# Edge stage: reordering of the ScalarE and TensorE software-pipeline stages, with window bounds loaded earlier

A Trainium2 kernel in raw Bass, reviewed for correctness before it was run.

## The reference

~~~python
import numpy as np
import jax
import jax.numpy as jnp
def _softmax(x, axis=-1):
    return jax.nn.softmax(x, axis=axis)
def _gelu(x):
    return jax.nn.gelu(x, approximate=True)
def _silu(x):
    return jax.nn.silu(x)
def _sigmoid(x):
    return jax.nn.sigmoid(x)
def _layernorm(x, axis=-1, eps=1e-05):
    m = jnp.mean(x, axis=axis, keepdims=True)
    v = jnp.var(x, axis=axis, keepdims=True)
    return (x - m) / jnp.sqrt(v + eps)
def _scatter_add(tgt, idx, src, axis=0):
    return tgt.at[idx].add(src)
def _segment_sum(src, seg, n):
    return jax.ops.segment_sum(src, seg, n)
kernel_name = 'mk_gnn_preln_d2_gnn_r8_1e467a'
def setup_inputs(seed: int=0):
    np.random.seed(seed)
    _w = jnp.asarray
    def _rec_inputs():
        import jax
        import jax.numpy as jnp
        _gk = jax.random.key(seed)
        x = -0.0003713 + 1 * jax.random.normal(jax.random.fold_in(_gk, 1), (6250, 256), jnp.float32)
        _s = jax.random.randint(jax.random.fold_in(_gk, 2), (100000,), 0, 6250, jnp.int32)
        _d = jax.random.randint(jax.random.fold_in(_gk, 3), (100000,), 0, 6250, jnp.int32)
        _loop = jnp.arange(6250, dtype=jnp.int32)
        src = jnp.concatenate([_s, _d, _loop])
        dst = jnp.concatenate([_d, _s, _loop])
        _o = jnp.argsort(dst, stable=True)
        src = src[_o]
        dst = dst[_o]
        edge_attr_2 = jax.random.uniform(jax.random.fold_in(_gk, 12), (206250, 2), jnp.float32, 0.0, 1)
        edge_attr_64 = -9.77346e-05 + 0.999888 * jax.random.normal(jax.random.fold_in(_gk, 13), (206250, 64), jnp.float32)
        return (x, src, dst, edge_attr_2, edge_attr_64)
    x, src, dst, edge_attr_2, edge_attr_64 = _rec_inputs()
    def _L0_gnn_setup():
        import jax, jax.numpy as jnp
        import numpy as np
        N, E = (6250, 100000)
        IN_FEATS, EDGE_FEATS = (256, 64)
        H, F = (8, 32)
        LRELU_SLOPE = 0.01
        key = jax.random.key(seed)
        ks = jax.random.split(key, 9)
        return {'h': jax.random.normal(ks[0], (N, IN_FEATS), jnp.float32), 'edge_features': jax.random.normal(ks[1], (E, EDGE_FEATS), jnp.float32), 'src': jax.random.randint(ks[2], (E,), 0, N, jnp.int32), 'dst': jax.random.randint(ks[3], (E,), 0, N, jnp.int32), 'W_w': jax.random.normal(ks[4], (IN_FEATS, H * F), jnp.float32) * 0.05, 'We_w': jax.random.normal(ks[5], (EDGE_FEATS, H * F), jnp.float32) * 0.05, 'a_src': jax.random.normal(ks[6], (H, F), jnp.float32) * 0.1, 'a_dst': jax.random.normal(ks[7], (H, F), jnp.float32) * 0.1, 'a_edge': jax.random.normal(ks[8], (H, F), jnp.float32) * 0.1}
    _L0_gnn_all = _L0_gnn_setup()
    _L0_gnn_in = {k: v for k, v in _L0_gnn_all.items() if k in ('W_w', 'We_w', 'a_src', 'a_dst', 'a_edge')}
    del _L0_gnn_all
    def _L1_gnn_setup():
        import jax, jax.numpy as jnp
        import numpy as np
        N_NODES = 12500
        N_EDGES = 200000
        IN_FEATS = 256
        OUT_FEATS = 64
        NUM_HEADS = 4
        key = jax.random.key(seed)
        k_h, k_adj, k_dir, k_wf, k_wr, k_af = jax.random.split(key, 6)
        h = jax.random.normal(k_h, (N_NODES, IN_FEATS), dtype=jnp.float32)
        adj = jax.random.randint(k_adj, (2, N_EDGES), 0, N_NODES, dtype=jnp.int64)
        bit = jax.random.randint(k_dir, (N_EDGES,), 0, 2).astype(jnp.float32)
        direction = jnp.stack([bit, 1.0 - bit], axis=1)
        s_w = float(np.sqrt(6.0 / (IN_FEATS + OUT_FEATS)))
        s_a = float(np.sqrt(6.0 / (NUM_HEADS + OUT_FEATS)))
        W_forward = jax.random.uniform(k_wf, (OUT_FEATS, IN_FEATS), jnp.float32, -s_w, s_w)
        W_reverse = jax.random.uniform(k_wr, (OUT_FEATS, IN_FEATS), jnp.float32, -s_w, s_w)
        attn_forward = jax.random.uniform(k_af, (1, NUM_HEADS, OUT_FEATS), jnp.float32, -s_a, s_a)
        return {'h': h, 'adj': adj, 'direction': direction, 'W_forward': W_forward, 'W_reverse': W_reverse, 'attn_forward': attn_forward}
    _L1_gnn_all = _L1_gnn_setup()
    _L1_gnn_in = {k: v for k, v in _L1_gnn_all.items() if k in ('W_forward', 'W_reverse', 'attn_forward')}
    del _L1_gnn_all
    return {'x': x, 'src': src, 'dst': dst, 'edge_attr_2': edge_attr_2, 'edge_attr_64': edge_attr_64, 'L0_gnn_W_w': _L0_gnn_in['W_w'], 'L0_gnn_We_w': _L0_gnn_in['We_w'], 'L0_gnn_a_src': _L0_gnn_in['a_src'], 'L0_gnn_a_dst': _L0_gnn_in['a_dst'], 'L0_gnn_a_edge': _L0_gnn_in['a_edge'], 'L1_gnn_W_forward': _L1_gnn_in['W_forward'], 'L1_gnn_W_reverse': _L1_gnn_in['W_reverse'], 'L1_gnn_attn_forward': _L1_gnn_in['attn_forward']}
def reference(x, src, dst, edge_attr_2, edge_attr_64, L0_gnn_W_w, L0_gnn_We_w, L0_gnn_a_src, L0_gnn_a_dst, L0_gnn_a_edge, L1_gnn_W_forward, L1_gnn_W_reverse, L1_gnn_attn_forward):
    import jax
    import jax.numpy as jnp
    def _L0_gnn_ref(h, edge_features, src, dst, W_w, We_w, a_src, a_dst, a_edge):
        import jax, jax.numpy as jnp
        import numpy as np
        N, E = (6250, 100000)
        IN_FEATS, EDGE_FEATS = (256, 64)
        H, F = (8, 32)
        LRELU_SLOPE = 0.01
        Wh = (h @ W_w).reshape(-1, H, F)
        We = (edge_features @ We_w).reshape(-1, H, F)
        s = jnp.einsum('ehf,hf->eh', Wh[src], a_src) + jnp.einsum('ehf,hf->eh', Wh[dst], a_dst) + jnp.einsum('ehf,hf->eh', We, a_edge)
        s = jnp.where(s > 0, s, LRELU_SLOPE * s)
        m = jax.ops.segment_max(s, dst, num_segments=N)
        ex = jnp.exp(s - m[dst])
        den = jax.ops.segment_sum(ex, dst, num_segments=N)
        a = ex / den[dst]
        msg = Wh[src] * a[:, :, None]
        h_new = jax.ops.segment_sum(msg, dst, num_segments=N)
        h_new = h_new.reshape(-1, H * F)
        return jax.nn.elu(h_new)
    def _L1_gnn_ref(h, adj, direction, W_forward, W_reverse, attn_forward):
        import jax, jax.numpy as jnp
        import numpy as np
        N_NODES = 12500
        N_EDGES = 200000
        IN_FEATS = 256
        OUT_FEATS = 64
        NUM_HEADS = 4
        N = h.shape[0]
        H = attn_forward.shape[1]
        h_fwd = h @ W_forward.T
        h_rev = h @ W_reverse.T
        src, dst = (adj[0], adj[1])
        messages = h_fwd[src] * direction[:, 0:1] + h_rev[src] * direction[:, 1:2]
        scores = jnp.einsum('ef,hf->eh', messages, attn_forward[0])
        scores = jax.nn.leaky_relu(scores, negative_slope=0.2)
        exp_scores = jnp.exp(scores - scores.max(axis=0, keepdims=True))
        sum_exp = jax.ops.segment_sum(exp_scores, dst, num_segments=N)
        norm = exp_scores / (sum_exp[dst] + 1e-10)
        outs = [jax.ops.segment_sum(messages * norm[:, hd:hd + 1], dst, num_segments=N) for hd in range(H)]
        out = jnp.stack(outs, axis=1)
        return out.reshape(N, -1)
    edge_index = jnp.stack([src, dst])
    h = jnp.maximum(_layernorm(x, axis=-1), 0.0)
    x = x + _L0_gnn_ref(h, edge_attr_64, src, dst, L0_gnn_W_w, L0_gnn_We_w, L0_gnn_a_src, L0_gnn_a_dst, L0_gnn_a_edge)
    h = jnp.maximum(_layernorm(x, axis=-1), 0.0)
    x = x + _L1_gnn_ref(h, edge_index, edge_attr_2, L1_gnn_W_forward, L1_gnn_W_reverse, L1_gnn_attn_forward)
    return x
_drawn_inputs = setup_inputs
def setup_inputs(seed=0):
    import zlib
    import numpy as np
    out = dict(_drawn_inputs(seed))
    spreads = {}
    factors = {'edge_attr_64': 4.866,
     'L0_gnn_We_w': 4.839,
     'L0_gnn_a_src': 2.708,
     'L0_gnn_a_dst': 55.64,
     'L0_gnn_a_edge': 4.706}
    for name, (base, spread) in spreads.items():
        noise = np.random.default_rng([zlib.crc32(name.encode()), seed]).standard_normal(out[name].shape)
        drawn = base * np.exp(spread * noise) if base else spread * noise
        out[name] = jnp.asarray(drawn.astype(out[name].dtype))
    for name, factor in factors.items():
        out[name] = (out[name] * factor).astype(out[name].dtype)
    return out
~~~

## The kernel before

This version passed the check below.

Parts that the change does not touch are left out, as marked.

~~~python
from contextlib import ExitStack
import concourse.bass as bass
from concourse import mybir
F32 = mybir.dt.float32
I32 = mybir.dt.int32
BF16 = mybir.dt.bfloat16
ALU = mybir.AluOpType
ACT = mybir.ActivationFunctionType
AX_X = mybir.AxisListType.X
P = 128
N = 6250
E = 206250
D = 256
EF = 64
EPS = 1e-5
H0, F0 = 8, 32
H1, F1 = 4, 64
RING = 4
J = 14
SB = P * J
KSB = -(-E // SB)
KSB += -KSB % RING
FRONT = KSB * SB - E
assert 0 < FRONT < SB
W = D + 8
W1 = 2 * F1 + 2 * H1
WIN = 64
MAX_WINDOWS = KSB + N // WIN + 1
NROWS = 6400
TILES = N // P
LAST0 = N - P
BIG = 1.0e30
NO_NODE = -1.0
# ... lines 34 to 51 left out
def bank(nc, ctx, name, shape):
# ... lines 53 to 55 left out
    whole = ctx.enter_context(nc.psum_tensor(name, [P, -(-size // 512) * 512], F32))
# ... lines 57 to 66 left out
def edge_tables(nc, src, dst, dst_f, src_pad, acc, adst, keep):
    with ExitStack() as ctx:
        def sb(name, shape, dt=F32):
            return ctx.enter_context(nc.sbuf_tensor(name, shape, dt))
        def sem(name):
            return ctx.enter_context(nc.semaphore(name))
        R = 125
# ... lines 74 to 86 left out
        ends_ps = ctx.enter_context(nc.psum_tensor("et_ends_ps", [P, 2 * KSB], F32))
# ... lines 88 to 189 left out
def node_stage(nc, layer, x, acc0, x1, table, adst, weights, keep):
# ... lines 191 to 194 left out
    CH = TILES // 4
    with ExitStack() as ctx:
        def sb(name, shape, dt=F32):
            return ctx.enter_context(nc.sbuf_tensor(tag + name, shape, dt))
        def sem(name):
            return ctx.enter_context(nc.semaphore(tag + name))
# ... lines 201 to 262 left out
        STORES = 1 if second else 2
# ... lines 264 to 295 left out
        def _(dve):
            V = nc.vector
# ... lines 298 to 448 left out
def edge_stage(nc, layer, table, dst_f, src_pad, attr, adst, acc, keep, gmax, rings):
    first_layer = layer == 0
    H = H0 if first_layer else H1
    TW = W if first_layer else W1
    HJ = H * J
    AF = EF if first_layer else 2
    tag = f"e{layer}_"
    with ExitStack() as ctx:
        def sb(name, shape, dt=F32):
            return ctx.enter_context(nc.sbuf_tensor(tag + name, shape, dt))
        def sem(name):
            return ctx.enter_context(nc.semaphore(tag + name))
# ... lines 461 to 500 left out
        carry_ps = ps("carry_ps", [1, W])
        if first_layer:
            old = sb("old", [P, H])
            both = sb("both", [P, 2, H, J])
# ... lines 505 to 530 left out
        s_pool_setup = sem("pool_setup")
        s_idx, s_dwin, s_att, s_rows = rings
        s_go = sem("slot_granted")
        s_gate = sem("gate")
# ... lines 535 to 550 left out
        s_stored = sem("stored")
        if first_layer:
            s_dstbc = [sem(f"dst_bc_in{b}") for b in range(2)]
            s_adw = sem("adst_win_in")
# ... lines 555 to 568 left out
        SCAN = 11 if first_layer else 17
        MAX = 13 if first_layer else 6
        FRESH = 2 if first_layer else 3
        def over_superblocks(eng, stages):
            def cycle(u, s):
                for lead, fn in stages:
# ... lines 575 to 583 left out
        def use(k, s, ring):
            before = 0 if first_layer else KSB // ring
            return before + (k // ring + 1 if isinstance(k, int) else (k - s) // ring + 1)
        def att_landed(k, s):
            return 16 * use(k, s, RING) + (16 * (layer + 1) if s == 0 else 0)
        def window_bounds(eng, k):
            lo = eng.value_load(keep["win_i"][0:1, bass.ds(k, 1)], min_val=0, max_val=MAX_WINDOWS)
            hi = eng.value_load(keep["win_i"][0:1, bass.ds(k + 1, 1)], min_val=1, max_val=MAX_WINDOWS)
            return lo, hi
        def window_row(eng, base, w, lo):
            return nc.s_assert_within(eng.snap(base + (w - lo) * WIN), 0, NROWS - WIN, skip_runtime_bounds_check_because=
                                      "a window begins at most WIN after its superblock's last destination")
        @block.sync
        def _(sp):
            def load(k, s):
# ... lines 599 to 608 left out
                if isinstance(k, int) and k == 0:
                    p0, j0 = FRONT // J, FRONT % J
                    part = J - j0
                    sp.wait_ge(s_setup, 1)
                    sp.dma_start(att[s][p0:p0 + 1, j0:J, :], attr[0:part, :].unsqueeze(0)).then_inc(s_att[s], 16)
                    sp.dma_start(att[s][p0 + 1:P, :, :], attr[part:SB - FRONT, :].rearrange("(p j) c -> p j c", j=J))\
                      .then_inc(s_att[s], 16)
                else:
                    sp.dma_start(att[s][:], attr[bass.ds(e0 - FRONT, SB), :].rearrange("(p j) c -> p j c", j=J))\
                      .then_inc(s_att[s], 16)
            def load_dst_bc(k, s):
                ge(sp, s_dstbc_used, k - 1)
                b = s % 2
                sp.dma_start(dst_bc[b][:], bc(dst_f[bass.ds(SB * k + 1, SB)], [WIN, SB], 0)).then_inc(s_dstbc[b], 16)
            def first_adst(k, s):
                base = sp.value_load(keep["base_i"][0:1, bass.ds(k, 1)], min_val=0, max_val=N - 1)
                lo, _ = window_bounds(sp, k)
                if not isinstance(k, int) or k > 0:
                    sp.wait_ge(s_adw, (lo + k) * 16)
                sp.dma_start(adst_win[:], adst[bass.ds(base, WIN), :]).then_inc(s_adw, 16)
            def next_adst(k, s):
                base = sp.value_load(keep["base_i"][0:1, bass.ds(k, 1)], min_val=0, max_val=N - 1)
                lo, hi = window_bounds(sp, k)
                with sp.Fori(lo, hi) as w:
                    row = window_row(sp, base, w + 1, lo)
                    sp.wait_ge(s_adw, (w + (k + 1)) * 16)
                    sp.sem_inc(s_gate, 1)
                    sp.wait_ge(s_spread, w + 1)
                    sp.dma_start(adst_win[:], adst[bass.ds(row, WIN), :]).then_inc(s_adw, 16)
            over_superblocks(sp, [(RING, load)] + (
                [(RING, load_dst_bc), (RING - 1, next_adst), (RING, first_adst)] if first_layer else []))
            if first_layer:
                _, hi = window_bounds(sp, KSB - 1)
                sp.wait_ge(s_adw, (hi + KSB) * 16)
                sp.sem_inc(s_gate, 1)
        @block.gpsimd
        def _(pool):
# ... lines 646 to 650 left out
            def gather(k, s):
# ... lines 652 to 654 left out
                for j in range(J):
                    pool.indirect_dma_start(rows[s][:, j, :], None, table[:, :],
                                            bass.IndirectOffsetOnAxis(ap=idx[s][:, j:j + 1], axis=0))\
                        .then_inc(s_rows[s], 16)
            over_superblocks(pool, [(0, gather)])
            if not first_layer:
                pool.wait_ge(s_scan, KSB * SCAN)
                nc.gpsimd.partition_all_reduce(gmax[:], keep["gmax_part"][:], P, bass.bass_isa.ReduceOp.max)\
# ... lines 663 to 665 left out
        def _(dve):
            V = nc.vector
# ... lines 668 to 677 left out
            def scores_and_scans(k, s):
# ... lines 679 to 681 left out
                dve.wait_ge(s_dwin[s], 32 * n)
                if not first_layer:
                    ge(dve, s_fresh, FRESH * (k - 1) + 1)
                c.done(V.tensor_scalar(drel[s][:], dw[:, 0:J + 1], keep["base_f"][:, bass.ds(k, 1)], None, ALU.subtract))
                c.done(V.tensor_copy(last_rel[s][:], keep["last_rel"][:, bass.ds(k, 1)]))
                c.done(V.tensor_scalar(headmask[:], dw[:, 1:J + 1], dw[:, 0:1], -BIG, ALU.not_equal, ALU.mult))
                c.done(V.tensor_scalar(tailmask[:], dw[:, 1:J + 1], dw[:, J + 1:J + 2], -BIG, ALU.not_equal, ALU.mult))
                c.done(V.tensor_tensor(cut[:], dw[:, 1:J + 2], dw[:, 0:J + 1], ALU.not_equal))
                c.after()
                c.done(V.tensor_scalar(link[:, 0:HJ].rearrange("p (h j) -> p h j", h=H)[:, :, 1:J],
                                       bc(cut[:, 1:J], [P, H, J - 1], 1), -BIG, None, ALU.mult))
                c.done(V.tensor_copy(edge_links[:, 0, :], headmask[:, J - 1:J].to_broadcast([P, H])))
                c.done(V.tensor_copy(edge_links[:, 1, :], tailmask[:, 0:1].to_broadcast([P, H])))
                ge(dve, s_z, 2 * k)
                dve.wait_ge(s_rows[s], 16 * J * n)
                if first_layer:
                    dve.wait_ge(s_edge_score, k + 1)
                    c.done(V.tensor_tensor(score[:], rows[s][:, :, D:D + H].rearrange("p j h -> p h j"),
                                           edge_score[b][:].rearrange("p j h -> p h j"), ALU.add))
                else:
                    dve.wait_ge(s_att[s], att_landed(k, s))
                    up = rows[s][:, :, 2 * F1:2 * F1 + 2 * H1].rearrange("p j (d h) -> p d h j", d=2)
                    c.done(V.tensor_tensor(t0[:], up[:, 0], bc(att[s][:, :, 0], hj, 1), ALU.mult))
                    c.done(V.tensor_tensor(t1[:], up[:, 1], bc(att[s][:, :, 1], hj, 1), ALU.mult))
                    c.after()
                    c.done(V.tensor_tensor(t2[:], t0[:], t1[:], ALU.add))
                    c.after()
                    c.done(V.scalar_tensor_tensor(score[:], t2[:], 0.2, t2[:], ALU.mult, ALU.max))
                c.after()
                if not first_layer:
                    if isinstance(k, int) and k == 0:
                        c.done(V.tensor_scalar(t0[:, 0, :], dw[:, 1:J + 1], NO_NODE, -BIG, ALU.is_equal, ALU.mult))
                        c.after()
                        c.done(V.tensor_tensor(t1[:], score[:], bc(t0[:, 0, :], hj, 1), ALU.add))
                        c.after()
                        c.done(V.tensor_reduce(keep["gmax_part"][:], t1[:], AX_X, ALU.max))
                    else:
                        c.done(V.tensor_reduce(kmax[:], score[:], AX_X, ALU.max))
                        c.after()
                        c.done(V.tensor_tensor(keep["gmax_part"][:], keep["gmax_part"][:], kmax[:], ALU.max))
                        c.done(V.memset(t0[:, 0, 0:1], 0.0))
                c.done(V.tensor_tensor_scan(flat(fwd), link[:, 0:HJ], flat(score), -BIG, ALU.add, ALU.max))
                c.done(V.tensor_tensor_scan(flat(bwd)[:, ::-1], link[:, 1:HJ + 1][:, ::-1], flat(score)[:, ::-1],
                                            -BIG, ALU.add, ALU.max))
                assert c.n == SCAN, (layer, c.n)
            def scans_across(k, s):
                c = high
                c.start(k * MAX)
                c.done(V.tensor_copy(fwd_T[:, 0:1], fwd_T[:, P:P + 1]))
                scan.start(k * SCAN)
                scan.after(SCAN)
                c.done(V.tensor_tensor(local[:], fwd[:], bwd[:], ALU.max))
                c.after(1)
                dve.wait_ge(s_links_T, k + 1)
                V.tensor_tensor_scan(fwd_T[:, 1:P + 1], links_T[:, 0, :], ends_ps[:, 0, :], fwd_T[:, 0:1],
                                     ALU.add, ALU.max).then_inc(s_T, 1)
                V.tensor_tensor_scan(bwd_T[:, 0:P][:, ::-1], links_T[:, 1, :][:, ::-1], ends_ps[:, 1, :][:, ::-1],
                                     -BIG, ALU.add, ALU.max).then_inc(s_T, 1)
            def maxima(k, s):
                b, c = s % 2, high
                c.start(k * MAX)
                c.n = 2
                if first_layer:
                    dve.wait_ge(s_node_score, k + 1)
                    part = lambda q: node_parts[b][:, :, q * H:(q + 1) * H].rearrange("p j h -> p h j")
                    c.done(V.tensor_tensor(node_two[:], part(0), part(1), ALU.add))
                dve.wait_ge(s_back, k + 1)
                c.done(V.tensor_tensor(from_prev[:], bc(headmask[:], hj, 1), bc(back_ps[:, 0, :], hj, 2), ALU.add))
                c.done(V.tensor_tensor(from_next[:], bc(tailmask[:], hj, 1), bc(back_ps[:, 1, :], hj, 2), ALU.add))
                if first_layer:
                    c.after(3)
                    c.done(V.tensor_tensor(node_score[:], node_two[:], part(2), ALU.add))
                    c.after(5)
                    c.done(V.tensor_tensor(across[:], from_prev[:], from_next[:], ALU.max))
                    c.after(6)
                    c.done(V.tensor_tensor(both[:, 0], score[:], node_score[:], ALU.add))
                    c.done(V.tensor_tensor(old[:], from_prev[:, :, 0], node_score[:, :, 0], ALU.add))
                    c.after(7)
                    c.done(V.tensor_tensor(top[:], across[:], local[:], ALU.max))
                    c.after(9)
                    c.done(V.scalar_tensor_tensor(old_l[:], old[:], 0.01, old[:], ALU.mult, ALU.max))
                    c.after(10)
                    c.done(V.tensor_tensor(both[:, 1], top[:], node_score[:], ALU.add))
                    c.after()
                    c.done(V.scalar_tensor_tensor(both_l[:], both[:], 0.01, both[:], ALU.mult, ALU.max))
                    c.after()
                    score_l, top_l, old_v = both_l[:, 0], both_l[:, 1], old_l[:]
                else:
                    c.after()
                    c.done(V.tensor_tensor(across[:], from_prev[:], from_next[:], ALU.max))
                    c.after()
                    c.done(V.tensor_tensor(top[:], across[:], local[:], ALU.max))
                    c.after()
                    score_l, top_l, old_v = score[:], top[:], from_prev[:, :, 0]
                assert c.n == MAX, (layer, c.n)
                ge(dve, s_exp, 2 * k)
                V.tensor_tensor(z[:], score_l, top_l, ALU.subtract).then_inc(s_z, 1)
                V.tensor_tensor(z_old[:], old_v, top_l[:, :, 0], ALU.subtract).then_inc(s_z, 1)
            def products(k, s):
                b = s % 2
                m = msg[b]
                dve.wait_ge(s_exp, 2 * k + 2)
                heads = m[:, :, 0:D].rearrange("p j (h f) -> p j h f", h=H)
                if first_layer:
                    V.tensor_tensor(heads, rows[s][:, :, 0:D].rearrange("p j (h f) -> p j h f", h=H),
                                    bc(m[:, :, D:D + H], [P, J, H, F0], 3), ALU.mult).then_inc(s_msg, 1)
                else:
                    prod = Chain(dve, s_prod)
                    prod.start(k)
                    dve.wait_ge(s_mix, 2 * J * k + 2 * J)
                    prod.done(V.tensor_tensor(mix[:], fwd_msg[b][:], rev_msg[b][:], ALU.add))
                    prod.after()
                    V.tensor_tensor(heads, bc(mix[:], [P, J, H, F1], 2), bc(m[:, :, D:D + H], [P, J, H, F1], 3),
                                    ALU.mult).then_inc(s_msg, 1)
            def carry_on(k, s):
                if isinstance(k, int) and k == 0:
                    V.memset(carry[:, 0:D], 0.0).then_inc(s_fresh, 1)
                    V.memset(carry[:, D:W], 0.0).then_inc(s_fresh, 1)
                    return
                V.tensor_tensor(carry[:, 0:D].rearrange("p (h f) -> p h f", h=H),
                                carry_ps[:, 0:D].rearrange("p (h f) -> p h f", h=H),
                                bc(fade[0:1, :], [1, H, D // H], 2), ALU.mult).then_inc(s_fresh, 1)
                V.tensor_tensor(carry[:, D:W].rearrange("p (g h) -> p g h", h=H),
                                carry_ps[:, D:W].rearrange("p (g h) -> p g h", h=H),
                                bc(fade[0:1, :], [1, 8 // H, H], 1), ALU.mult).then_inc(s_fresh, 1)
            def onehots(s, ready):
                b = s % 2
                V.tensor_tensor(onehot[b][:], bc(iota[:], [P, J, WIN], 1), bc(drel[s][:, 1:J + 1], [P, J, WIN], 2),
                                ALU.is_equal).then_inc(ready, 1)
                V.tensor_scalar(onehot_carry[b][:], iota[0:1, :], drel[s][0:1, 0:1], None, ALU.is_equal)\
                    .then_inc(ready, 1)
                V.tensor_tensor(pick_last[b][:], rowid[0:WIN, :], last_rel[s][0:WIN, :], ALU.is_equal).then_inc(ready, 1)
            def first_onehots(k, s):
                onehots(s, s_hot)
            def next_onehots(k, s):
                lo, hi = window_bounds(dve, k)
                with dve.Fori(lo, hi) as w:
                    dve.wait_ge(s_carry, w + 2)
                    V.tensor_scalar(drel[s][:], drel[s][:], -float(WIN), None, ALU.add).then_inc(s_next_hot, 1)
                    V.tensor_scalar(last_rel[s][:], last_rel[s][:], -float(WIN), None, ALU.add).then_inc(s_next_hot, 1)
                    dve.wait_ge(s_next_hot, 5 * w + 3)
                    onehots(s, s_next_hot)
                    dve.wait_ge(s_next_hot, 5 * w + 6)
            def segment_maximum(k, s):
                V.tensor_tensor(msg[s % 2][:, :, D + H:W].rearrange("p j h -> p h j"), top[:],
                                bc(cut[:, 1:J + 1], hj, 1), ALU.mult).then_inc(s_fresh, 1)
            dve.sem_inc(s_next_hot, 1)
            over_superblocks(dve, [(1, maxima)] + ([] if first_layer else [(1, segment_maximum)]) + [
                (2, scores_and_scans), (1, first_onehots), (1, products), (0, next_onehots), (1, carry_on),
                (2, scans_across)])
        @block.scalar
        def _(act):
            def node_onehots(i, b):
                act.wait_ge(s_act, i * 3 + 1)
                nc.scalar.activation(dist[:], dst_bc[b][:], ACT.Abs, bias=minus_node[:, 0:1]).then_inc(s_act, 1)
                act.wait_ge(s_act, i * 3 + 2)
                nc.scalar.activation(node_hot[:], dist[:], ACT.Relu, bias=1.0, scale=-1.0).then_inc(s_node_hot, 1)
                act.wait_ge(s_node_hot, i + 1)
                act.sem_inc(s_act, 1)
            def first_node_onehots(k, s):
                lo, _ = window_bounds(act, k)
                i, b = act.snap(lo + k), s % 2
                nc.scalar.copy(minus_node[:], keep["minus_node"][0:WIN, bass.ds(k, 1)]).then_inc(s_act, 1)
                act.wait_ge(s_dstbc[b], 16 * use(k, b, 2))
                node_onehots(i, b)
            def next_node_onehots(k, s):
                lo, hi = window_bounds(act, k)
                with act.Fori(lo, hi) as w:
                    i = act.snap(w + (k + 1))
                    act.wait_ge(s_spread, w + 1)
                    nc.scalar.activation(minus_node[:], minus_node[:], ACT.Copy, bias=-float(WIN)).then_inc(s_act, 1)
                    node_onehots(i, s % 2)
                act.sem_inc(s_dstbc_used, 1)
            def copy_att(k, s):
                act.wait_ge(s_attp, k + 1)
                ge(act, s_ae, k)
                nc.scalar.copy(att_T[:], att_ps).then_inc(s_attT, 1)
            def copy_node_parts(k, s):
                ge(act, s_z, 2 * k - 2)
                act.wait_ge(s_ad, k + 1)
                nc.scalar.copy(node_parts[s % 2][:], ad_ps).then_inc(s_node_score, 1)
            def copy_edge_score(k, s):
                act.wait_ge(s_ae, k + 1)
                nc.scalar.copy(edge_score[s % 2][:], ae_ps).then_inc(s_edge_score, 1)
            def exps(k, s):
                act.wait_ge(s_z, 2 * k + 2)
                ge(act, s_fresh, FRESH * k)
                nc.scalar.activation(msg[s % 2][:, :, D:D + H].rearrange("p j h -> p h j"), z[:], ACT.Exp)\
                    .then_inc(s_exp, 1)
                nc.scalar.activation(fade[:], z_old[:], ACT.Exp).then_inc(s_exp, 1)
            def links(k, s):
                act.wait_ge(s_ends, k + 1)
                nc.scalar.copy(links_T[:], ends_ps[:, 2:4, :]).then_inc(s_links_T, 1)
            def directed(k, s):
                b = s % 2
                act.wait_ge(s_rows[s], 16 * J * use(k, s, RING))
                ge(act, s_msg, k - 1)
                for j in range(J):
                    nc.scalar.activation(fwd_msg[b][:, j, :], rows[s][:, j, 0:F1], ACT.Copy,
                                         scale=att[s][:, j, 0:1]).then_inc(s_mix, 1)
                    nc.scalar.activation(rev_msg[b][:, j, :], rows[s][:, j, F1:2 * F1], ACT.Copy,
                                         scale=att[s][:, j, 1:2]).then_inc(s_mix, 1)
                act.wait_ge(s_mix, 2 * J * k + 2 * J)
                act.sem_inc(s_att_used, 1)
            def evacuate(k, s):
                base = act.value_load(keep["base_i"][0:1, bass.ds(k, 1)], min_val=0, max_val=N - 1)
                lo, hi = window_bounds(act, k)
                with act.Fori(lo, hi) as w:
                    row = window_row(act, base, w, lo)
                    act.wait_ge(s_mm, w + 1)
                    act.wait_ge(s_stored, 16 * w + 16)
                    act.wait_ge(s_carry, w + 1)
                    nc.scalar.copy(out_rows[:], sums_ps).then_inc(s_out, 1)
                    act.wait_ge(s_out, w + 1)
                    act.dma_start(acc[bass.ds(row, WIN), :], out_rows[:]).then_inc(s_stored, 16)
            act.sem_inc(s_stored, 16)
            over_superblocks(act, [(1, exps)] + ([(3, first_node_onehots)] if first_layer else []) + [
                (0, evacuate), (2, links)] + (
                [(3, copy_att), (3, next_node_onehots), (3, copy_node_parts), (3, copy_edge_score)]
                if first_layer else [(2, directed)]))
            _, hi = window_bounds(act, KSB - 1)
            act.wait_ge(s_stored, 16 * hi + 16)
            act.sem_inc(s_gate, 1)
        @block.tensor
        def _(pe):
            pe.wait_ge(s_pool_setup, 4)
            pe.wait_ge(s_dve_setup, 4)
            def turn_att(k, s):
                pe.wait_ge(s_att[s], att_landed(k, s))
                ge(pe, s_attT, k)
                for q in range(J // 2):
                    last = nc.tensor.transpose(att_ps[:, q, :], att[s][:, 2 * q:2 * q + 2, :].rearrange("p j c -> p (j c)"),
                                               ident[:])
                last.then_inc(s_attp, 1)
            def spread(k, s):
                flat = ad_ps.rearrange("p j h -> p (j h)")
                lo, hi = window_bounds(pe, k)
                ge(pe, s_node_score, k)
                nc.tensor.matmul(flat, zero_row[:, 0:P], zero_row[:, 0:3 * HJ], start=True, stop=False,
                                 skip_group_check=True)
                with pe.Fori(lo, hi) as w:
                    pe.wait_ge(s_node_hot, w + (k + 1))
                    pe.wait_ge(s_adw, (w + (k + 1)) * 16)
                    hot = node_hot[:].rearrange("p (e j) -> p j e", j=J)
                    for j in range(J):
                        last = nc.tensor.matmul(ad_ps[:, j, :], hot[:, j, :], adst_win[:], start=False, stop=False,
                                                skip_group_check=True)
                    last.then_inc(s_spread, 1)
                nc.tensor.matmul(flat, zero_row[:, 0:P], zero_row[:, 0:3 * HJ], start=False, stop=True,
                                 skip_group_check=True).then_inc(s_ad, 1)
            def edge_scores(k, s):
                pe.wait_ge(s_attT, k + 1)
                ge(pe, s_edge_score, k)
                for q in range(J // 2):
                    last = nc.tensor.matmul(ae_ps[:, 2 * q:2 * q + 2, :].rearrange("p j h -> p (j h)"),
                                            att_T[:, q, :], edge_w[:], start=True, stop=True)
                last.then_inc(s_ae, 1)
                pe.sem_inc(s_att_used, 1)
            def turn_ends(k, s):
                pe.wait_ge(s_scan, (k + 1) * SCAN)
                nc.tensor.transpose(ends_ps[:, 0, :], fwd[:, :, J - 1], ident[:])
                nc.tensor.transpose(ends_ps[:, 1, :], bwd[:, :, 0], ident[:])
                nc.tensor.transpose(ends_ps[:, 2, :], edge_links[:, 0, :], ident[:])
                nc.tensor.transpose(ends_ps[:, 3, :], edge_links[:, 1, :], ident[:]).then_inc(s_ends, 1)
            def turn_back(k, s):
                pe.wait_ge(s_T, 2 * k + 2)
                pe.sem_inc(s_gate, 1)
                nc.tensor.transpose(back_ps[:, 0, :], fwd_T[:, 0:P], ident[0:H, 0:H])
                nc.tensor.transpose(back_ps[:, 1, :], bwd_T[:, 1:P + 1], ident[0:H, 0:H]).then_inc(s_back, 1)
            def sum_windows(k, s):
                b = s % 2
                lo, hi = window_bounds(pe, k)
                with pe.Fori(lo, hi) as w:
                    pe.wait_ge(s_msg, k + 1)
                    pe.wait_ge(s_hot, 3 * k + 3)
                    pe.wait_ge(s_next_hot, 5 * w + 1)
                    for j in range(J):
                        nc.tensor.matmul(sums_ps, onehot[b][:, j, :], msg[b][:, j, :], start=(j == 0), stop=False)
                    pe.wait_ge(s_fresh, FRESH * k + FRESH)
                    pe.sem_inc(s_gate, 1)
                    nc.tensor.matmul(sums_ps, onehot_carry[b][:], carry[:], start=False, stop=True).then_inc(s_mm, 1)
                    pe.wait_ge(s_out, w + 1)
                    pe.sem_inc(s_gate, 1)
                    nc.tensor.matmul(carry_ps, pick_last[b][:], out_rows[:], start=True, stop=True).then_inc(s_carry, 1)
            pe.sem_inc(s_carry, 1)
            over_superblocks(pe, [(0, sum_windows), (2, turn_ends)] + (
                [(3, turn_att), (3, spread), (3, edge_scores), (2, turn_back)] if first_layer else [(2, turn_back)]))
def final_stage(nc, x1, acc, gmax, out):
    with ExitStack() as ctx:
        def sb(name, shape, dt=F32):
            return ctx.enter_context(nc.sbuf_tensor("f_" + name, shape, dt))
        def sem(name):
            return ctx.enter_context(nc.semaphore("f_" + name))
        x_in = [sb(f"x{s}", [P, D]) for s in range(RING)]
        sums = [sb(f"sums{s}", [P, W]) for s in range(RING)]
        y = [sb(f"y{s}", [P, D]) for s in range(RING)]
        gap = [sb(f"gap{s}", [P, H1]) for s in range(RING)]
        gap_exp = [sb(f"gap_exp{s}", [P, H1]) for s in range(RING)]
        den = sb("den", [P, 2 * H1])
        agg = sb("agg", [P, D])
        s_in = [sem(f"in{s}") for s in range(RING)]
        s_gap = sem("gap_ready")
        s_exp = sem("exp_ready")
        s_dve = sem("steps")
        s_y = sem("y_ready")
        s_st = [sem(f"stored{s}") for s in range(RING)]
        block = ctx.enter_context(nc.Block())
        @block.sync
        def _(sp):
            def load(t, s, r0):
                ge(sp, s_y, t - RING + 1)
                sp.dma_start(x_in[s][:], x1[bass.ds(r0, P), :]).then_inc(s_in[s], 16)
                sp.dma_start(sums[s][:], acc[bass.ds(r0, P), :]).then_inc(s_in[s], 16)
            over_tiles(sp, [(0, load)])
        @block.vector
        def _(dve):
            c = Chain(dve, s_dve)
            heads = lambda ap: ap.rearrange("p (h f) -> p h f", h=H1)
            def gaps(t, s, r0):
                dve.wait_ge(s_in[s], 32 * use_of(t, s))
                nc.vector.tensor_tensor(gap[s][:], gmax[:], sums[s][:, D + H1:W], ALU.subtract).then_inc(s_gap, 1)
            def add(t, s, r0):
                c.start(3 * t)
                dve.wait_ge(s_exp, t + 1)
                c.done(nc.vector.scalar_tensor_tensor(den[:, 0:H1], gap_exp[s][:], 1e-10, sums[s][:, D:D + H1],
                                                      ALU.mult, ALU.add))
                c.after()
                c.done(nc.vector.reciprocal(den[:, H1:2 * H1], den[:, 0:H1]))
                c.after()
                c.done(nc.vector.tensor_tensor(heads(agg[:]), heads(sums[s][:, 0:D]),
                                               bc(den[:, H1:2 * H1], [P, H1, F1], 2), ALU.mult))
                c.after()
                ge(dve, s_st[s], 16 * (use_of(t, s) - 1))
                nc.vector.tensor_tensor(y[s][:], agg[:], x_in[s][:], ALU.add).then_inc(s_y, 1)
            over_tiles(dve, [(0, gaps), (1, add)])
        @block.scalar
        def _(act):
            def gap_exps(t, s, r0):
                act.wait_ge(s_gap, t + 1)
                ge(act, s_y, t - RING + 1)
                nc.scalar.activation(gap_exp[s][:], gap[s][:], ACT.Exp).then_inc(s_exp, 1)
            def store(t, s, r0):
                act.wait_ge(s_y, t + 1)
                if isinstance(t, int) and t == TILES:
                    act.wait_ge(s_st[(TILES - 1) % RING], 16 * use_of(TILES - 1, (TILES - 1) % RING))
                act.dma_start(out[bass.ds(r0, P), :], y[s][:]).then_inc(s_st[s], 16)
            over_tiles(act, [(0, gap_exps), (2, store)])
            for s in range(RING):
                act.wait_ge(s_st[s], 16 * (-(-(TILES + 1 - s) // RING)))
def gnn_kernel(nc, x, src, dst, edge_attr_2, edge_attr_64, W_w, We_w, a_src, a_dst, a_edge, W_forward, W_reverse,
               attn_forward, out):
    table0 = nc.dram_tensor("table0", [N, W], F32).ap()
    table1 = nc.dram_tensor("table1", [N, W1], F32).ap()
    adst = nc.dram_tensor("adst", [NROWS, 3 * H0], BF16).ap()
    acc0 = nc.dram_tensor("acc0", [NROWS, W], F32).ap()
    acc1 = nc.dram_tensor("acc1", [NROWS, W], F32).ap()
    x1 = nc.dram_tensor("x1", [N, D], F32).ap()
    dst_f = nc.dram_tensor("dst_f", [KSB * SB + J + 2], F32).ap()
    src_pad = nc.dram_tensor("src_pad", [KSB * SB], I32).ap()
    with ExitStack() as ctx:
        def sb(name, shape, dt=F32):
            return ctx.enter_context(nc.sbuf_tensor(name, shape, dt))
        keep = {
            "base_i": sb("base_i", [1, KSB], I32), "win_i": sb("win_i", [1, KSB + 1], I32),
            "base_f": sb("base_f", [P, KSB]), "last_rel": sb("last_rel_all", [P, KSB]),
            "minus_node": sb("minus_node_all", [P, KSB]), "edge_w": sb("edge_w", [P, 2 * H0]),
            "gmax_part": sb("gmax_part", [P, H1]),
        }
        gmax = sb("gmax", [P, H1])
        rings = [[ctx.enter_context(nc.semaphore(f"{name}_in{s}")) for s in range(RING)]
                 for name in ("idx", "dwin", "att", "rows")]
        edge_tables(nc, src, dst, dst_f, src_pad, (acc0, acc1), adst, keep)
        node_stage(nc, 0, x, None, None, table0, adst,
                   {"W": W_w, "We": We_w, "a_src": a_src, "a_dst": a_dst, "a_edge": a_edge}, keep)
        edge_stage(nc, 0, table0, dst_f, src_pad, edge_attr_64, adst, acc0, keep, gmax, rings)
        node_stage(nc, 1, x, acc0, x1, table1, None, {"Wf": W_forward, "Wr": W_reverse, "attn": attn_forward}, keep)
        edge_stage(nc, 1, table1, dst_f, src_pad, edge_attr_2, None, acc1, keep, gmax, rings)
        final_stage(nc, x1, acc1, gmax, out)
_INS = ['x', 'src', 'dst', 'edge_attr_2', 'edge_attr_64', 'L0_gnn_W_w', 'L0_gnn_We_w', 'L0_gnn_a_src', 'L0_gnn_a_dst',
        'L0_gnn_a_edge', 'L1_gnn_W_forward', 'L1_gnn_W_reverse', 'L1_gnn_attn_forward']
_OUTS = [((6250, 256), 'float32')]
def kernel(**inputs):
    import numpy as _np
    import concourse.bacc as _bacc
    from concourse import mybir as _mybir
    from concourse.bass_utils import run_bass_kernel_spmd as _run
    nc = _bacc.Bacc("TRN2", target_bir_lowering=False, num_devices=1)
    arrays, args = {}, []
    for name in _INS:
        a = _np.ascontiguousarray(inputs[name])
        arrays[f"in_{name}_dram"] = a
        args.append(nc.dram_tensor(f"in_{name}_dram", a.shape, _mybir.dt.from_np(a.dtype), kind="ExternalInput").ap())
    for i, (shape, dtype) in enumerate(_OUTS):
        dt = _mybir.dt.from_np(_np.dtype(dtype))
        args.append(nc.dram_tensor(f"out_{i}_dram", shape, dt, kind="ExternalOutput").ap())
    gnn_kernel(nc, *args)
    r = _run(nc, [arrays], core_ids=[0])
    got = tuple(r.results[0][f"out_{i}_dram"] for i in range(len(_OUTS)))
    return got[0]
~~~

## The change

The change shortens the per-superblock critical path of the edge stage. In the second layer ScalarE now scales the gathered rows by direction right after the exponentials, ahead of evacuating the window sums, and it waits for the edge attributes itself. TensorE reads the window bounds of both its loops at the head of the cycle, before it waits for the cross-partition scans. The `turn_back` stage moves from the end of one cycle to the start of the next, so register loads no longer sit between the transposes and the window matmuls.

~~~diff
--- before.py
+++ after.py
@@ -874,8 +874,9 @@
                 nc.scalar.copy(links_T[:], ends_ps[:, 2:4, :]).then_inc(s_links_T, 1)
             def directed(k, s):
                 b = s % 2
                 act.wait_ge(s_rows[s], 16 * J * use(k, s, RING))
+                act.wait_ge(s_att[s], att_landed(k, s))
                 ge(act, s_msg, k - 1)
                 for j in range(J):
                     nc.scalar.activation(fwd_msg[b][:, j, :], rows[s][:, j, 0:F1], ACT.Copy,
                                          scale=att[s][:, j, 0:1]).then_inc(s_mix, 1)
@@ -894,19 +895,24 @@
                     nc.scalar.copy(out_rows[:], sums_ps).then_inc(s_out, 1)
                     act.wait_ge(s_out, w + 1)
                     act.dma_start(acc[bass.ds(row, WIN), :], out_rows[:]).then_inc(s_stored, 16)
             act.sem_inc(s_stored, 16)
-            over_superblocks(act, [(1, exps)] + ([(3, first_node_onehots)] if first_layer else []) + [
-                (0, evacuate), (2, links)] + (
+            over_superblocks(act, [(1, exps), (3, first_node_onehots) if first_layer else (2, directed),
+                                   (0, evacuate), (2, links)] + (
                 [(3, copy_att), (3, next_node_onehots), (3, copy_node_parts), (3, copy_edge_score)]
-                if first_layer else [(2, directed)]))
+                if first_layer else []))
             _, hi = window_bounds(act, KSB - 1)
             act.wait_ge(s_stored, 16 * hi + 16)
             act.sem_inc(s_gate, 1)
         @block.tensor
         def _(pe):
             pe.wait_ge(s_pool_setup, 4)
             pe.wait_ge(s_dve_setup, 4)
+            bounds = {}
+            def sum_bounds(k, s):
+                bounds["sum"] = window_bounds(pe, k)
+            def spread_bounds(k, s):
+                bounds["spread"] = window_bounds(pe, k)
             def turn_att(k, s):
                 pe.wait_ge(s_att[s], att_landed(k, s))
                 ge(pe, s_attT, k)
                 for q in range(J // 2):
@@ -914,9 +920,9 @@
                                                ident[:])
                 last.then_inc(s_attp, 1)
             def spread(k, s):
                 flat = ad_ps.rearrange("p j h -> p (j h)")
-                lo, hi = window_bounds(pe, k)
+                lo, hi = bounds["spread"]
                 ge(pe, s_node_score, k)
                 nc.tensor.matmul(flat, zero_row[:, 0:P], zero_row[:, 0:3 * HJ], start=True, stop=False,
                                  skip_group_check=True)
                 with pe.Fori(lo, hi) as w:
@@ -949,9 +955,9 @@
                 nc.tensor.transpose(back_ps[:, 0, :], fwd_T[:, 0:P], ident[0:H, 0:H])
                 nc.tensor.transpose(back_ps[:, 1, :], bwd_T[:, 1:P + 1], ident[0:H, 0:H]).then_inc(s_back, 1)
             def sum_windows(k, s):
                 b = s % 2
-                lo, hi = window_bounds(pe, k)
+                lo, hi = bounds["sum"]
                 with pe.Fori(lo, hi) as w:
                     pe.wait_ge(s_msg, k + 1)
                     pe.wait_ge(s_hot, 3 * k + 3)
                     pe.wait_ge(s_next_hot, 5 * w + 1)
@@ -963,10 +969,11 @@
                     pe.wait_ge(s_out, w + 1)
                     pe.sem_inc(s_gate, 1)
                     nc.tensor.matmul(carry_ps, pick_last[b][:], out_rows[:], start=True, stop=True).then_inc(s_carry, 1)
             pe.sem_inc(s_carry, 1)
-            over_superblocks(pe, [(0, sum_windows), (2, turn_ends)] + (
-                [(3, turn_att), (3, spread), (3, edge_scores), (2, turn_back)] if first_layer else [(2, turn_back)]))
+            over_superblocks(pe, ([(3, spread_bounds)] if first_layer else []) + [
+                (0, sum_bounds), (1, turn_back), (0, sum_windows), (2, turn_ends)] + (
+                [(3, turn_att), (3, spread), (3, edge_scores)] if first_layer else []))
 def final_stage(nc, x1, acc, gmax, out):
     with ExitStack() as ctx:
         def sb(name, shape, dt=F32):
             return ctx.enter_context(nc.sbuf_tensor("f_" + name, shape, dt))
~~~

## The check

The check is the build for the chip, then a run in the instruction-level simulator with its race detector on. The run must end, and the outputs must be finite and agree with the reference within bounds. The ways it can end:

A. it passes
B. a data race: two accesses to the same memory (SBUF, PSUM or DRAM) that nothing orders, a PSUM bank conflict among them
C. a semaphore race: a wait that different increments can meet, or an increment or clear that is not ordered with a wait and can change what the wait sees
D. deadlock or hang: instructions wait on each other for ever, whether the build finds the cycle, the simulator stops, or the run times out
E. NaN or inf turns up in an output or on the way
F. wrong values: finite, but they differ from the reference by more than the check allows
G. a read of memory that was never written or still holds another tile's data, or an access out of bounds
H. the build refuses the kernel: no space, an operand or instruction that the hardware rules do not allow, or a check of the builder such as low-precision accumulation
I. the chip stops the program with an error

## The review, before the run

`over_superblocks` is partly hidden. Its stages read as (lead, fn), with cycle u running fn on superblock u+lead.

**TensorE order.** The old cycle u ended with `turn_back(u+2)`, and cycle u+1 began with `sum_windows(u+1)`. The new cycle u+1 begins with `turn_back(u+2)`, then `sum_windows(u+1)`. The instruction sequence is therefore unchanged except for where the register loads sit. In the second-layer prologue both versions give `turn_ends(0)`, `turn_back(0)`, `turn_ends(1)`, `turn_back(1)`, `sum_windows(0)`. The orderings for `ends_ps`, `back_ps` and `carry_ps` carry over.

**Bounds dictionary.** `sum_bounds` and `sum_windows` share lead 0, and `spread_bounds` and `spread` share lead 3. Each pair is emitted or skipped together, so no stale Python value survives. `win_i` is not written in this block. Two more registers stay live across the inner `Fori`, a small pressure risk.

**ScalarE order.** First layer: the list is unchanged. Second layer: it was exps(u+1), evacuate(u), links(u+2), directed(u+2), and is now exps(u+1), directed(u+2), evacuate(u), links(u+2).

**What `links` used to imply.** `links(k)` waits for `s_ends`, which follows `s_scan` and hence DVE's own wait on `s_att`. That had covered the attribute load for `directed`. The new `act.wait_ge(s_att[s], att_landed(k, s))` replaces it. Count for slot 0 at k=0 in the second layer: KSB=116, so use=30. 16·30+32=512, which equals 29 first-layer uses plus one extra DMA, then two DMAs for k=0: 32 DMAs of 16.

**`fwd_msg` and `rev_msg`.** There are two buffers. `ge(act, s_msg, k - 1)` means `products(k-2)` is finished, and its final multiply follows `prod.after()` on the add that reads them. DVE waits for `2*J*k + 2*J` on `s_mix`, 28 increments per superblock from ScalarE alone. Safe.

**Rows.** `directed` still waits `16 * J * use(k, s, RING)`. `gather(k)` must wait for its slot's earlier readers. Its guard is hidden, but the first layer needs `products` finished, and in the second layer that implies `directed` too.

**Deadlock.** `directed(u+2)` now blocks `evacuate(u)`. It needs rows and attributes for u+2, whose loads depend on superblock u-2, and `products(u)`. The preceding `exps(u+1)` waits `s_fresh >= 3(u+1)`, so `carry_on(u)`, and with it `products(u)`, is already past. None of this needs `evacuate(u)`. In the prologue, `directed(0)` needs only loads and gathers.

**Least trusted place.** `directed` ends with `act.sem_inc(s_att_used, 1)`, which presumably lets SP reload `att[s]` for k+4. Formerly that increment came after `links(k)`, so DVE's reads of `att[s]` in `scores_and_scans(k)` were finished. Now it can fire while DVE is still there, since `exps(k-1)` only shows that `maxima(k-1)` is done.

This is safe only if `load` has another DVE guard before the attribute DMA. It very probably does. `dwin[s]`, by all appearances loaded in the same function, is read by `scores_and_scans` too. In the first layer TensorE raises `s_att_used` in `edge_scores`, before those reads, so `s_att_used` cannot protect `dwin`. A DVE-derived wait must exist, and the attribute DMA is last in SP's program order. A guard counting only the scan steps before DVE's last read of `att[s]`, or one limited to the first layer, would leave a race.

**Numerics, shapes, first writes.** The arithmetic, access patterns and initialisations are unchanged. The accumulation groups in `sums_ps` and `ad_ps` keep their start flags and order. PSUM bank use is unchanged.

Chances: A 79%, B 11%, C 2%, D 4%, E 0.5%, F 1%, G 0.5%, H 1.5%, I 0.5%.

Forecast: A

## The result

The version passed the check.

## An earlier try

An earlier version of this change failed with a data race:

~~~text
RaceCondition: Single-core race (core 0)
READ(e1_att0) without proper synchronization with prior op WRITE(e1_att0) which is DVE instruction #5600, but this READ is only synchronized with DVE instructions through #5595.
Prior Instruction I-9393 : DVE Memset out=[dt.float32@e1_att0_set:[[28, 128], [1, 28]]] mode=Const constant=0  update:S[e1_setup]++1
Current Instruction I-10792 : ACT Activation wait:S[rows_in0]>=6720 out=[dt.float32@e1_fwd_msg0_set:[[896, 128], [1, 64]]] in=[dt.float32@e1_rows0_set:[[1904, 128], [1, 64]], 0, dt.float32@e1_att0_set:[[28, 128], [1, 1]], 0] func=ActivationFunctionType.Copy  update:S[e1_fwd_rev_ready]++1
~~~

From that version to this one:

~~~diff
--- before.py
+++ after.py
@@ -869,18 +869,19 @@
                 nc.scalar.activation(msg[s % 2][:, :, D:D + H].rearrange("p j h -> p h j"), z[:], ACT.Exp)\
                     .then_inc(s_exp, 1)
                 nc.scalar.activation(fade[:], z_old[:], ACT.Exp).then_inc(s_exp, 1)
             def links(k, s):
                 act.wait_ge(s_ends, k + 1)
                 nc.scalar.copy(links_T[:], ends_ps[:, 2:4, :]).then_inc(s_links_T, 1)
             def directed(k, s):
                 b = s % 2
                 act.wait_ge(s_rows[s], 16 * J * use(k, s, RING))
+                act.wait_ge(s_att[s], att_landed(k, s))
                 ge(act, s_msg, k - 1)
                 for j in range(J):
                     nc.scalar.activation(fwd_msg[b][:, j, :], rows[s][:, j, 0:F1], ACT.Copy,
                                          scale=att[s][:, j, 0:1]).then_inc(s_mix, 1)
                     nc.scalar.activation(rev_msg[b][:, j, :], rows[s][:, j, F1:2 * F1], ACT.Copy,
                                          scale=att[s][:, j, 1:2]).then_inc(s_mix, 1)
                 act.wait_ge(s_mix, 2 * J * k + 2 * J)
                 act.sem_inc(s_att_used, 1)
             def evacuate(k, s):
~~~

## Which parts matter

Each of these was run through the same check:

- the change without its part at lines 878 to 878 (from `ge(act, s_msg, k - 1)`) of the kernel before: failed with a data race ("RaceCondition: Single-core race (core 0) / READ(e1_att0) without proper synchronization with prior op WRITE(e1_att0) which is DVE instruction #5600, but this READ is only synchronized with DVE instructions through #5595. / Prior Instruction I-9393 : DVE Memset out=[dt.float32@e1_att0_set:[[28, 128], [1, 28]]] mode=Const constant=0  update:S[e1_setup]++1")
- the change without its part at lines 898 to 901 (from `over_superblocks(act, [(1, exps)] + ([(3, first_node_onehots)] if firs`) of the kernel before: passed the check

## Why

The risky move is on ScalarE in the second layer. `directed` goes from last in its cycle to second, ahead of `evacuate` and `links`.

**What the old order supplied.** `directed(k)` used to follow `links(k)`. That stage waits `act.wait_ge(s_ends, k + 1)`, `turn_ends` waits `pe.wait_ge(s_scan, (k + 1) * SCAN)`, and DVE reaches that count only after its own `dve.wait_ge(s_att[s], att_landed(k, s))`. ScalarE thus inherited the order of everything written to `att[s]`, although its own stage had no wait on `s_att`.

**What the runs decide.** With the new order and no attribute wait, the earlier try raced on `e1_att0`. Its reading instruction waits `S[rows_in0]>=6720`. KSB is 116, so `use(0, 0, RING)` is 29 + 1 = 30, and 16·14·30 = 6720: this is `directed(0)`. Removing only the new wait gives the same race. Removing only the ScalarE reorder passes, and the kernel before, with neither and without the TensorE part, passes. By the code, then, the reorder makes the wait necessary, and the wait does no harm in the old order.

**Why one wait covers two writers.** The reported prior write is a DVE memset of `att[0]`, not a DMA. FRONT is 1622, so superblock 0 loads only the last two slots of partition 115 and partitions 116 to 127. The other places keep what the memset wrote. The memset raises the setup semaphore, SP waits `sp.wait_ge(s_setup, 1)` before the two attribute DMAs, and those DMAs raise `s_att[0]`. Waiting on `s_att[0]` therefore orders ScalarE after the memset as well.

**The count.** `att_landed(0, 0)` is 16·30 + 32 = 512. The first layer leaves 30 DMAs of 16, which is 480, and superblock 0 of the second layer adds two. A wait of plain `16 * use(k, s, RING)` would be 480, already met before any second-layer load (not run).

**Message buffers.** `ge(act, s_msg, k - 1)` puts `directed(k)` after `products(k-2)`, the last reader of that half of `fwd_msg` and `rev_msg`. DVE waits for 28 increments of `s_mix` per superblock.

**Progress.** `directed(u+2)` now stands in front of `evacuate(u)`. It needs `products(u)`, which `exps(u+1)` already implies through `ge(act, s_fresh, FRESH * k)`: at k = u+1 that is every increment through `carry_on(u)`. Its row and attribute loads have guards in left-out lines. The run ended, so no cycle formed.

**TensorE.** `turn_back` at lead 1 before `sum_windows` gives, apart from the register loads, the same sequence as lead 2 at the end of the previous cycle. `sum_bounds` and `spread_bounds` have the leads of their users, so each loop gets its own superblock's bounds. A different lead would run the wrong windows (not run).

**Not settled.** `act.sem_inc(s_att_used, 1)` can now precede DVE's reads of `att[s]`. The pass under the race detector shows no race there, but the guard in `load` is left out, so the wait that orders it is not visible. The TensorE part was never left out alone. The race report names only the memset; whether the attribute DMAs of later superblocks would also have raced was not run.

## On a chip

No chip run is shown. The Trainium skill's "DMA: Bandwidth & Descriptors" says that only the full increment means a DMA's data has landed, and 512 is the full count of both attribute DMAs of superblock 0, so the order should hold on silicon as long as the slot's next load, whose guard is in left-out lines, is not in flight before that count is reached. Whether the new stage order saves time there rests on nothing shown.

## The review in hindsight

The forecast was right. The deciding step was the paragraph on what `links` used to imply: it traced `s_ends` to `s_scan` to DVE's wait on `s_att`, and counted the replacement wait to 512. The failed earlier try confirms that this link was the one at stake.

There is one real gap. The review said the old chain had covered "the attribute load". The race actually reported was against a DVE memset of the same buffer. The memset's lines are left out, but the printed `sp.wait_ge(s_setup, 1)` and the partial loads of superblock 0 suggest that something else fills the rest of `att[0]`, and that the wait on `s_att` reaches it only through SP.

Its least trusted place, the earlier `s_att_used` increment, was argued from a guard it could not see. No race appeared there.

## What to carry to other kernels

When a stage moves earlier in an engine's order, list the waits of the stages it used to follow and ask which of its operands only those waits covered. Then add a direct wait for each such operand. Count every writer of the buffer, initial memsets included, and check that the new wait reaches each one, if need be through the engine that issued the DMA. Where a semaphore is carried over from an earlier phase, work out its leftover value and check that the wait lies above it by every increment of the new writes it must cover.
